# A change to a kernel

A Trainium2 kernel in Tile for eight cores. Each change is traced through the code before it is run; then its result is given, and at the end why.

## The inputs

From the reference program:

~~~python
kernel_name = 'mk_prb_d1_jaxref_r8_58298f'
_drawn_inputs = setup_float32
def setup_float32(seed: int=0):
    np.random.seed(seed)
    _w = jnp.asarray
    def _L0_attn_setup():
        import jax, jax.numpy as jnp
        import numpy as np
        N_HEAD = 16
        key = jax.random.key(0)
        k1, k2, k3, k4, k5 = jax.random.split(key, 5)
        B, T, C = (8, 256, 128)
        hs = C // N_HEAD
        return {'ids': jax.random.normal(k1, (B, T, C), dtype=jnp.float32), 'qkv_w': jax.random.normal(k2, (3 * hs, C), dtype=jnp.float32) * C ** (-0.5), 'qkv_b': jax.random.normal(k3, (3 * hs,), dtype=jnp.float32) * 0.02, 'proj_w': jax.random.normal(k4, (C, C), dtype=jnp.float32) * C ** (-0.5), 'proj_b': jax.random.normal(k5, (C,), dtype=jnp.float32) * 0.02}
    _L0_attn_in = _L0_attn_setup()
    def _L0_ffn_setup():
        import jax, jax.numpy as jnp
        import numpy as np
        B, T, D, FF, E, TOP_K = (4, 256, 128, 512, 8, 2)
        key = jax.random.key(0)
        k0, k1, k2, k3 = jax.random.split(key, 4)
        x = jax.random.normal(k0, (B, T, D), dtype=jnp.float32)
        router_w = jax.random.normal(k1, (E, D), dtype=jnp.float32) * D ** (-0.5)
        w1 = jax.random.normal(k2, (E, D, FF), dtype=jnp.float32) * D ** (-0.5)
        w2 = jax.random.normal(k3, (E, FF, D), dtype=jnp.float32) * FF ** (-0.5)
        return {'x': x, 'router_w': router_w, 'w1': w1, 'w2': w2}
    _L0_ffn_in = _L0_ffn_setup()
    _d = {'L0_attn_ids': _L0_attn_in['ids'], 'L0_attn_qkv_w': _L0_attn_in['qkv_w'], 'L0_attn_qkv_b': _L0_attn_in['qkv_b'], 'L0_attn_proj_w': _L0_attn_in['proj_w'], 'L0_attn_proj_b': _L0_attn_in['proj_b'], 'L0_ffn_router_w': _L0_ffn_in['router_w'], 'L0_ffn_w1': _L0_ffn_in['w1'], 'L0_ffn_w2': _L0_ffn_in['w2']}
    _x0 = _d['L0_attn_ids']
    _d['L0_attn_ids'] = jax.random.normal(jax.random.fold_in(jax.random.key(0), 1), (16, 256, 128), dtype=_x0.dtype)
    del _x0
    return _d
def setup_float32(seed=0):
    import zlib
    import numpy as np
    out = dict(_drawn_inputs(seed))
    spreads = {}
    factors = {'L0_attn_proj_b': 198.065,
     'L0_ffn_router_w': 8.0,
     'L0_ffn_w1': 7.826,
     'L0_ffn_w2': 7.146,
     'L0_attn_qkv_b': 2.726}
    for name, (base, spread) in spreads.items():
        noise = np.random.default_rng([zlib.crc32(name.encode()), seed]).standard_normal(out[name].shape)
        drawn = base * np.exp(spread * noise) if base else spread * noise
        out[name] = jnp.asarray(drawn.astype(out[name].dtype))
    for name, factor in factors.items():
        out[name] = (out[name] * factor).astype(out[name].dtype)
    return out
def setup_inputs():
    return {k: jnp.asarray(v).astype(jnp.bfloat16) for k, v in setup_float32(0).items()}
~~~

## The kernel

This version passes the check below.

~~~python
import numpy as np
import ml_dtypes
import concourse.bass as bass
from concourse import mybir
BF = mybir.dt.bfloat16
F32 = mybir.dt.float32
ALU = mybir.AluOpType
ACTF = mybir.ActivationFunctionType
AX = mybir.AxisListType
ET = mybir.EngineType
def input_shard_spec():
    return {"L0_attn_ids": (None, ("core_a", "core_b", "hbm"), None)}
def _consts():
    P = 128
    i = np.arange(P)
    b = np.arange(16)
    c1 = np.zeros((P, 288))
    c1[:, 0:128] = np.eye(P)
    c2 = c1[:, 128:]
    c2[:, 0:16] = (i % 16)[:, None] < b[None, :]
    c2[:, 16:32] = (i % 16)[:, None] == b[None, :]
    c2[:, 32:48] = (i // 8)[:, None] == b[None, :]
    c2[:, 48:52] = (i // 32)[:, None] == np.arange(4)[None, :]
    c2[:, 64:128] = np.broadcast_to((1024.0 * np.arange(8))[:, None], (8, 8)).reshape(64)
    def blk(n):
        return i[:, None] // n == i[None, :] // n
    cb = np.concatenate([
        blk(32) & (i[:, None] <= i[None, :]),
        blk(8) & (i[:, None] < i[None, :]),
        i[:, None] >= i[None, :],
        np.broadcast_to(np.arange(1, 65), (P, 64)),
    ], axis=1)
    perm = np.zeros((P, 2, 2, P), np.float32)
    for h in range(2):
        for u in range(2):
            perm[:, h, u, :] = 2 * i[:, None] + u - 128 * h == i[None, :]
    c3 = np.zeros((8, P, 9), np.float32)
    for pid in range(8):
        c3[pid, :, 0] = i // 16 < pid
        c3[pid, :, 1:9] = np.arange(8) < pid
    return (c1.astype(ml_dtypes.bfloat16), cb.astype(ml_dtypes.bfloat16), c3,
            perm.reshape(P, 512).astype(ml_dtypes.bfloat16))
def kernel(tc, ins, outs):
    nc = tc.nc
    x, out = ins["L0_attn_ids"], outs[0]
    qkv_w, qkv_b = ins["L0_attn_qkv_w"], ins["L0_attn_qkv_b"]
    proj_w, proj_b = ins["L0_attn_proj_w"], ins["L0_attn_proj_b"]
    rw, w1, w2 = ins["L0_ffn_router_w"], ins["L0_ffn_w1"], ins["L0_ffn_w2"]
    c1_np, cb_np, c3_np, perm_np = _consts()
    perm_d = nc.inline_tensor(perm_np, name="perm_d")
    cb_d = nc.inline_tensor(cb_np, name="cb_d")
    c1_d = nc.inline_tensor(c1_np, name="c1_d")
    c3_d = nc.inline_tensor(c3_np, name="c3_d")
    with (
        tc.sbuf_pool(name="sb", bufs=1) as sb,
        tc.sbuf_pool(name="hp", bufs=6) as hp,
        tc.psum_pool(name="pu", bufs=2) as pu,
        tc.psum_pool(name="py", bufs=2) as py,
        tc.psum_pool(name="ps", bufs=1) as ps,
        tc.psum_pool(name="pm", bufs=1) as pm,
        tc.manual_schedule(engines={ET.PE, ET.Activation, ET.DVE, ET.SP, ET.Pool}),
    ):
        xs = sb.tile([128, 4, 128], BF, name="xs")
        c12 = sb.tile([128, 288], BF, name="c12")
        ident, c2 = c12[:, 0:128], c12[:, 128:288]
        cb = sb.tile([128, 448], BF, name="cb")
        perm = sb.tile([128, 2, 2, 128], BF, name="perm")
        xsd = sb.tile([128, 2, 128], BF, name="xsd")
        c3 = sb.tile([128, 9], F32, name="c3")
        wsm = sb.tile([8, 4, 128], BF, name="wsm")
        pw = sb.tile([128, 128], BF, name="pw")
        w8a = sb.tile([128, 128], BF, name="w8a")
        nc.gpsimd.memset(w8a[:], 0.0)
        qb = sb.tile([1, 24], BF, name="qb")
        w1s = sb.tile([128, 8, 512], BF, name="w1s")
        w2s = sb.tile([128, 8, 512], BF, name="w2s")
        call = sb.tile([128, 8], BF, name="call")
        sall = sb.tile([128, 8, 8], F32, name="sall")
        every = [sb.tile([64, 16, 128], BF, name=f"every{t}") for t in range(2)]
        every.append(sb.tile([128, 8, 256], BF, name="every2"))
        nc.sync.dma_start(out=xs[:].rearrange("p t c -> p (t c)"),
                          in_=x[:, :, :].rearrange("b (q t) c -> (b q) (t c)", t=4))
        nc.sync.dma_start(out=c12[:], in_=c1_d[:, :])
        pid = nc.scalar.partition_id()
        nc.scalar.dma_start(out=c3[:], in_=c3_d[bass.ds(pid, 1), :, :].rearrange("o p f -> p (o f)"))
        nc.sync.dma_start(out=wsm[:, 3, :], in_=rw[:, :])
        nc.sync.dma_start(out=wsm[:, 0:3, :], in_=qkv_w[:, :].rearrange("(g r) c -> r g c", g=3))
        def load_w1(e):
            nc.sync.dma_start(out=w1s[:, e, :], in_=w1[e, :, :])
        def load_w2(e):
            nc.sync.dma_start(out=w2s[:, e, :], in_=w2[e, :, :].rearrange("(p k) d -> p (k d)", k=4))
        load_w1(0)
        load_w1(1)
        load_w2(0)
        nc.sync.dma_start(out=qb[:], in_=qkv_b[None, :])
        load_w2(1)
        load_w1(2)
        nc.sync.dma_start(out=cb[:], in_=cb_d[:, :])
        nc.sync.dma_start(out=pw[:], in_=proj_w[:, :])
        load_w1(3)
        load_w2(2)
        nc.sync.dma_start(out=w8a[8:9, :], in_=proj_b[None, :])
        load_w2(3)
        load_w1(4)
        load_w2(4)
        nc.sync.dma_start(out=perm[:].rearrange("p h u m -> p (h u m)"), in_=perm_d[:, :])
        load_w1(5)
        load_w2(5)
        xq = x[:, :, :].rearrange("b (q t) c -> (b q) t c", t=4)
        for h in range(2):
            nc.sync.dma_start(out=xsd[:, h, :], in_=xq[64 * h:64 * h + 64, 0:2, :])
        for e in (6, 7):
            load_w1(e)
            load_w2(e)
        bdi, bd8, low, slot = cb[:, 0:128], cb[:, 128:256], cb[:, 256:384], cb[:, 384:448]
        thr = c2[:, 64:128].rearrange("p (c e) -> p c e", c=8)
        eps = sb.tile([128, 1], F32, name="eps")
        nc.vector.memset(eps[:], 1e-5)
        ones = sb.tile([128, 256], BF, name="ones")
        nc.vector.memset(ones[:], 1.0)
        junk = sb.tile([128, 1], F32, name="junk")
        nc.scalar.activation(junk[:], eps[:], ACTF.Sqrt)
        zz = sb.tile([128, 8], F32, name="zz")
        nc.vector.memset(zz[:], 0.0)
        cx = sb.tile([128, 8], BF, name="cx")
        nc.vector.memset(cx[:], 0.0)
        cum = sb.tile([128, 4, 9], F32, name="cum")
        nc.vector.memset(cum[:], 0.0)
        ohT = sb.tile([128, 512], BF, name="ohT")
        vt = sb.tile([128, 4, 128], BF, name="vt")
        kr = sb.tile([128, 512], BF, name="kr")
        w8b = sb.tile([128, 128], BF, name="w8b")
        spre = sb.tile([128, 128], BF, name="spre")
        warm = pu.tile([128, 256], F32, name="warm", tag="up")
        misc = pm.tile([128, 512], F32, name="misc")
        def warm_up(n, w=256):
            for _ in range(n):
                nc.tensor.matmul(warm[:, 0:w], ones[:, 0:128], ones[:, 0:w], start=True, stop=True)
        warm_up(9)
        cc = tc.collective(replica_groups=[list(range(8))],
                           shared_outs=[call[:], sall[:]] + [t_[:] for t_ in every], sems=6)
        with cc as cc:
            st = sb.tile([128, 4, 6], F32, name="st")
            mv = sb.tile([128, 4, 2], F32, name="mv")
            std = sb.tile([128, 2], F32, name="std")
            ve = sb.tile([128, 2], F32, name="ve")
            mhalf = sb.tile([128, 2], F32, name="mhalf")
            nc.gpsimd.memset(mhalf[:], -0.5)
            for z in (vt[:].rearrange("p t c -> p (t c)"), kr[:], w8b[:], spre[:], ohT[:]):
                nc.gpsimd.memset(z, 0.0)
            nc.gpsimd.memset(ohT[0:9, :], 1.0)
            rstd = sb.tile([128, 4], F32, name="rstd")
            xn = sb.tile([128, 4, 128], BF, name="xn")
            xnT = sb.tile([128, 512], BF, name="xnT")
            xn4 = xnT[:].rearrange("c (p t) -> c t p", t=4)
            xnd = xnT[:].rearrange("c (p t) -> c p t", t=4)[:, :, 0:2]
            xT = sb.tile([128, 512], BF, name="xT")
            wTs = sb.tile([128, 4, 8], BF, name="wTs")
            def stats(ts):
                for t in ts:
                    nc.vector.bn_stats(out=st[:, t, :], in_=xs[:, t, :])
            def aggr(ts):
                for t in ts:
                    nc.vector.bn_aggr(out=mv[:, t, :], in_=st[:, t, :])
            def norm(ts):
                for t in ts:
                    nc.vector.tensor_scalar(xn[:, t, :], xs[:, t, :], mv[:, t, 0:1], rstd[:, t:t + 1],
                                            ALU.subtract, ALU.mult)
            def xn_transpose(b):
                xnT_ps = ps.tile([128, 256], BF, name="xnT_ps", tag="ps")
                for t in range(2):
                    nc.tensor.transpose(xnT_ps[:, t * 128:(t + 1) * 128], xn[:, 2 * b + t, :], ident)
                nc.vector.tensor_copy(xn4[:, 2 * b:2 * b + 2, :], xnT_ps[:].rearrange("c (u p) -> c u p", u=2))
            L16 = sb.tile([128, 16], BF, name="L16")
            nc.gpsimd.tensor_scalar(L16[:], c2[:, 16:32], c3[:, 0:1], None, ALU.mult)
            nc.gpsimd.tensor_tensor(L16[:], L16[:], c2[:, 0:16], ALU.add)
            Ls = sb.tile([128, 16, 8], BF, name="Ls")
            nc.gpsimd.tensor_copy(Ls[:], L16[:, :, None].to_broadcast([128, 16, 8]))
            stats((0, 1))
            aggr((0, 1))
            nc.scalar.activation(std[:], mv[:, 0:2, 1], ACTF.Sqrt, bias=eps[:])
            nc.scalar.activation(junk[:], eps[:], ACTF.Gelu)
            stats((2, 3))
            warm_up(3)
            xT_ps = pu.tile([128, 512], BF, name="xT_ps", tag="up")
            for t in range(4):
                nc.tensor.transpose(xT_ps[:, t * 128:(t + 1) * 128], xs[:, t, :], ident)
            warm_up(1)
            wT_ps = py.tile([128, 4, 8], BF, name="wT_ps", tag="y")
            for g in range(4):
                nc.tensor.transpose(wT_ps[:, g, :], wsm[:, g, :], ident[0:8, 0:8])
            warm_up(1, 128)
            nc.vector.reciprocal(rstd[:, 0:2], std[:])
            aggr((2,))
            norm((0, 1))
            nc.vector.tensor_copy(wTs[:], wT_ps[:])
            nc.vector.tensor_copy(xT[:], xT_ps[:])
            xn_transpose(0)
            aggr((3,))
            nc.vector.tensor_scalar(ve[:], mv[:, 2:4, 1], 1e-5, None, ALU.add)
            nc.gpsimd.tensor_tensor(rstd[:, 2:4], ve[:], mhalf[:], ALU.pow)
            wr = sb.tile([128, 2, 128], BF, name="wr")
            nc.gpsimd.tensor_copy(wr[:].rearrange("o g (b d) -> o g b d", b=16),
                                  wTs[:, 0:2, None, :].to_broadcast([128, 2, 16, 8]))
            units = ([((0, e), (1, e)) for e in range(5)] + [((2, e), (2, e + 1)) for e in (0, 2, 4, 6)] +
                     [((0, 5), (0, 6)), ((0, 7), (1, 5)), ((1, 6), (1, 7))])
            last = len(units) - 1
            ups, hs, ys, bank = {}, {}, {}, {}
            slots = sb.tile([128, 64, 16], BF, name="slots")
            nc.gpsimd.tensor_copy(slots[:], slot[:, :, None].to_broadcast([128, 64, 16]))
            xg = [sb.tile([128, 4, 2, 64], BF, name=f"xg{j}") for j in range(2)]
            S = sb.tile([128, 64, 16], BF, name="S")
            wS = [sb.tile([128, 4, 2, 64], BF, name=f"wS{j}") for j in range(2)]
            PT = sb.tile([128, 8, 128], BF, name="PT")
            yb = [sb.tile([128, 2, 128], BF, name=f"yb{j}") for j in range(4)]
            def up(u):
                ups[u] = pu.tile([128, 1024], F32, name="up", tag="up")
                both = units[u][0][1] == units[u][1][1]
                for j, (t, e) in enumerate(units[u][:1] if both else units[u]):
                    w1v = w1s[:, e, :].rearrange("d (p k) -> d k p", k=4)
                    n = 256 if both else 128
                    if both:
                        rhs = xnd
                    elif t < 2:
                        rhs = xnd[:, 64 * t:64 * t + 64, :]
                    else:
                        rhs = xg[e // 4][:, e % 4, :, :].rearrange("d t s -> d (t s)")
                    for k in range(4):
                        o = (j * 4 + k) * n
                        nc.tensor.matmul(ups[u][:, o:o + n], w1v[:, k, :], rhs, start=True, stop=True)
            def gel(u):
                hs[u] = hp.tile([128, 1024], BF, name="h")
                p = ups.pop(u)
                if u == last:
                    nc.scalar.activation(hs[u][:, 0:512], p[:, 0:512], ACTF.Gelu)
                    nc.scalar.activation(hs[u][:, 512:1024], p[:, 512:1024], ACTF.Gelu)
                else:
                    nc.scalar.activation(hs[u][:], p[:], ACTF.Gelu)
            def down(u):
                if u % 2 == 0 or u > 3:
                    bank[0] = py.tile([128, 2, 2, 128], F32, name="y", tag="y")
                ys[u] = bank[0][:, u % 2, :, :]
                y = [ys[u][:, 0, :], ys[u][:, 1, :]]
                if u == last:
                    y2 = ps.tile([128, 128], F32, name="y2", tag="ps")
                    y[1] = y2[:]
                h = hs.pop(u)
                both = units[u][0][1] == units[u][1][1]
                for j, (t, e) in enumerate(units[u]):
                    for k in range(4):
                        o = k * 256 + j * 128 if both else (j * 4 + k) * 128
                        nc.tensor.matmul(y[j], h[:, o:o + 128], w2s[:, e, k * 128:(k + 1) * 128],
                                         start=(k == 0), stop=(k == 3))
                if units[u][0][0] < 2:
                    ys[u] = y
            acc = sb.tile([128, 2, 128], F32, name="acc")
            res = sb.tile([128, 4, 128], BF, name="res")
            W = sb.tile([128, 2, 8], F32, name="W")
            Wd = sb.tile([128, 2, 8], F32, name="Wd")
            at = sb.tile([128, 4, 128], F32, name="at")
            def accum(u):
                if units[u][0][0] == 2:
                    nc.vector.tensor_copy(yb[units[u][0][1] // 2][:], ys.pop(u))
                    return
                for (t, e), y in zip(units[u], ys.pop(u)):
                    w = Wd[:, t, e:e + 1]
                    if e == 0:
                        nc.vector.tensor_scalar(acc[:, t, :], y, w, None, ALU.mult)
                    else:
                        dst = res if e == 7 else acc
                        nc.vector.scalar_tensor_tensor(dst[:, t, :], y, w, acc[:, t, :], ALU.mult, ALU.add)
            def combine(u):
                for j, (_, e) in enumerate(units[u]):
                    for t in range(2):
                        nc.tensor.matmul(cts[t], PT[64 * t:64 * t + 64, e, :], yb[e // 2][64 * t:64 * t + 64, j, :],
                                         start=(e == 0), stop=(e == 7), skip_group_check=True)
            def send(i, t, b0, b1):
                n = 16 if t < 2 else 8
                src = res[:, t, :] if t < 2 else res[:, 2:4, :].rearrange("p u c -> p (u c)")
                dst = every[t][8 * b0:8 * b1, :, :]
                cc.remote_dma_broadcast_einops(dst, src[n * b0:n * b1, :], remote_sem=cc.sems[i],
                                               repeat="R (b i) f -> S (b R) i f", sizes={"i": n})
                cc.wait_inc(cc.sems[i], 16, acquire=[dst])
                ob = 8 * t if t < 2 else 0
                ov = out[ob + b0:ob + b1, :, :].rearrange("b (r q t) c -> (b r) q t c", r=8, t=4)
                ov = ov[:, :, 0:2, :] if t < 2 else ov[:, :, 2:4, :]
                nc.sync.dma_start(out=ov.rearrange("p q t c -> p q (t c)"),
                                  in_=dst.rearrange("p (q t) c -> p q (t c)", q=8))
            lg_ps = misc[:, 0:40].rearrange("p (t e) -> p t e", t=5)
            nc.tensor.matmul(lg_ps[:, 4, :], ones[:, 0:128], wTs[:, 3, :], start=True, stop=True)
            warm_up(1)
            for t in range(4):
                nc.tensor.matmul(lg_ps[:, t, :], xT[:, t * 128:(t + 1) * 128], wTs[:, 3, :],
                                 start=True, stop=True)
            warm_up(1, 128)
            up(0)
            up(1)
            ssum = sb.tile([128, 8], F32, name="ssum")
            nc.vector.tensor_copy(ssum[:], lg_ps[:, 4, :])
            lg = sb.tile([128, 4, 8], F32, name="lg")
            ms = sb.tile([128, 4, 8], F32, name="ms")
            nc.vector.tensor_tensor(ms[:], mv[:, :, 0:1].to_broadcast([128, 4, 8]),
                                    ssum[:, None, :].to_broadcast([128, 4, 8]), ALU.mult)
            nc.vector.tensor_tensor(lg[:], lg_ps[:, 0:4, :], ms[:], ALU.subtract)
            srt = sb.tile([128, 4, 8], F32, name="srt")
            for t in range(4):
                nc.vector.max(out=srt[:, t, :], in_=lg[:, t, :])
            dd = sb.tile([128, 4], F32, name="dd")
            nc.vector.tensor_tensor(dd[:], srt[:, :, 0], srt[:, :, 1], ALU.subtract)
            mask = sb.tile([128, 4, 8], BF, name="mask")
            nc.vector.tensor_tensor(mask[:], lg[:], srt[:, :, 1:2].to_broadcast([128, 4, 8]), ALU.is_ge)
            nc.vector.tensor_tensor(dd[:], dd[:], rstd[:], ALU.mult)
            norm((2, 3))
            filler = py.tile([128, 256], F32, name="filler", tag="y")
            def fill(n):
                for _ in range(n):
                    nc.tensor.matmul(filler[:], ones[:, 0:128], ones[:], start=True, stop=True)
            fill(3)
            cnt_ps = misc[0:16, 40:48]
            for t in range(4):
                nc.tensor.matmul(cnt_ps, c2[:, 32:48], mask[:, t, :],
                                 start=(t == 0), stop=(t == 3))
            cnt = sb.tile([16, 8], BF, name="cnt")
            nc.vector.tensor_copy(cnt[:], cnt_ps)
            cc.remote_dma_broadcast_einops(call[:], cnt[:], remote_sem=cc.sems[0], repeat="R b e -> S (R b) e")
            cc.wait_inc(cc.sems[0], 16, acquire=[call[:]])
            th = sb.tile([128, 4], F32, name="th")
            gel(0)
            nc.scalar.activation(th[:], dd[:], ACTF.Tanh, scale=0.5)
            gel(1)
            up(2)
            gel(2)
            xn_transpose(1)
            qbr = sb.tile([1, 2, 128], BF, name="qbr")
            nc.gpsimd.tensor_copy(qbr[:].rearrange("o g (b d) -> o g b d", b=16),
                                  qb[:, 0:16].rearrange("o (g d) -> o g d", g=2)[:, :, None, :]
                                  .to_broadcast([1, 2, 16, 8]))
            m1 = sb.tile([128, 4, 8], F32, name="m1")
            nc.vector.tensor_tensor(m1[:], lg[:], srt[:, :, 0:1].to_broadcast([128, 4, 8]), ALU.is_ge)
            kv4 = misc[:, 64:128].rearrange("p (t c) -> p t c", t=4)
            nc.tensor.matmul(kv4, ones[0:1, 0:128], qb[:, None, 8:24].to_broadcast([1, 4, 16]),
                             start=True, stop=False, skip_group_check=True)
            for t in range(4):
                nc.tensor.matmul(kv4[:, t, :], xnT[:, t * 128:(t + 1) * 128], wTs[:, 1:3, :],
                                 start=False, stop=(t == 3), skip_group_check=True)
            for g in range(2):
                nc.tensor.matmul(misc[:, 128 + g:129 + g], qbr[:, g, :], ones[0:1, 0:1], start=True, stop=True,
                                 skip_group_check=True)
            k_ps = ps.tile([128, 512], F32, name="k_ps", tag="ps")
            nc.tensor.matmul(k_ps[:], wr[:, 1, :], xnT[:], start=True, stop=True)
            up(3)
            nc.vector.scalar_tensor_tensor(m1[:], m1[:], 2.0, mask[:], ALU.mult, ALU.subtract)
            nc.vector.tensor_copy(vt[:, :, 0:8], kv4[:, :, 8:16])
            kx = sb.tile([128, 4, 4, 8], BF, name="kx")
            nc.vector.tensor_tensor(kx[:], kv4[:, :, None, 0:8].to_broadcast([128, 4, 4, 8]),
                                    c2[:, None, 48:52, None].to_broadcast([128, 4, 4, 8]), ALU.mult)
            qkb = sb.tile([128, 2], F32, name="qkb")
            nc.vector.tensor_copy(qkb[:], misc[:, 128:130])
            nc.scalar.activation(kr[0:8, :], k_ps[0:8, :], ACTF.Identity, bias=qkb[0:8, 1:2])
            gel(3)
            st_ps = misc[:, 136:144]
            for t in range(4):
                nc.tensor.matmul(st_ps[32 * t:32 * t + 32, :], kx[:, t, :, :], vt[:, t, 0:8],
                                 start=True, stop=True)
            wt = sb.tile([128, 4, 8], F32, name="wt")
            nc.vector.scalar_tensor_tensor(wt[:], m1[:], 0.5, th[:, :, None].to_broadcast([128, 4, 8]),
                                           ALU.mult, ALU.mult)
            nc.vector.scalar_tensor_tensor(wt[:], mask[:], 0.5, wt[:], ALU.mult, ALU.add)
            nc.vector.tensor_tensor_scan(cx[:, 1:8], call[:, 0:7], zz[:, 0:7], 0.0, ALU.add, ALU.add)
            pos_ps = misc[:, 144:176].rearrange("p (t e) -> p t e", t=4)
            def pos_mm(t0, t1, lhsT, rhs, start=False):
                if len(rhs.shape) == 2:
                    rhs = rhs[:, None, :].to_broadcast([128, t1 - t0, 8])
                nc.tensor.matmul(pos_ps[:, t0:t1, :], lhsT, rhs, start=start, stop=False, skip_group_check=True)
            for t in range(4):
                pos_mm(0, 4, bd8, mask[:, t, :], t == 0)
            for t in range(3):
                pos_mm(t + 1, 4, ident, mask[:, t, :])
            pos_mm(0, 4, Ls[:].rearrange("p b i -> p (b i)"), call[:])
            nc.tensor.matmul(pos_ps, ones[:, 0:128], cx[:, None, :].to_broadcast([128, 4, 8]),
                             start=False, stop=True, skip_group_check=True)
            with nc.allow_low_precision("bf16 weights feed a bf16 matmul"):
                nc.vector.reduce_sum(w8b[:, 0:8], pw[:].rearrange("c (h d) -> c d h", d=8), axis=AX.X)
            stt = sb.tile([128, 8], F32, name="stt")
            nc.vector.tensor_copy(stt[:], st_ps)
            cc.remote_dma_broadcast_einops(sall[:], stt[:], remote_sem=cc.sems[1], repeat="R p f -> S p R f")
            cc.wait_inc(cc.sems[1], 16, acquire=[sall[:]])
            ge = [sb.tile([128, 2, 8, 8], F32, name=f"ge{j}") for j in range(2)]
            for t in (2, 0):
                nc.vector.tensor_tensor(ge[t // 2][:], pos_ps[:, t:t + 2, None, :].to_broadcast([128, 2, 8, 8]),
                                        thr[:, None, :, :].to_broadcast([128, 2, 8, 8]), ALU.is_ge)
            for t in (2, 0):
                nc.vector.tensor_tensor(ge[t // 2][:], ge[t // 2][:],
                                        wt[:, t:t + 2, None, :].to_broadcast([128, 2, 8, 8]), ALU.mult)
            for t in (2, 0):
                nc.vector.reduce_sum(cum[:, t:t + 2, 0:8], ge[t // 2][:], axis=AX.X)
            Wb = sb.tile([128, 2, 8], BF, name="Wb")
            nc.vector.tensor_tensor(W[:], cum[:, 2:4, 0:8], cum[:, 2:4, 1:9], ALU.subtract)
            nc.vector.tensor_tensor(Wb[:], cum[:, 0:2, 0:8], cum[:, 0:2, 1:9], ALU.subtract)
            cm = sb.tile([128, 8, 2], BF, name="cm")
            nc.vector.tensor_scalar(cm[:], W[:].rearrange("p t c -> p c t"), 0.0, None, ALU.is_gt)
            down(0)
            up(4)
            q_ps = ps.tile([128, 512], F32, name="q_ps", tag="ps")
            nc.tensor.matmul(q_ps[:], wr[:, 0, :], xnT[:], start=True, stop=True)
            rk_ps = misc[:, 192:208]
            nc.tensor.matmul(rk_ps, low, cm[:].rearrange("p c t -> p (c t)"), start=True, stop=True)
            wd_ps = misc[:, 176:192].rearrange("p (h e) -> p h e", h=2)
            for h in range(2):
                for u in range(2):
                    nc.tensor.matmul(wd_ps[:, h, :], perm[:, h, u, :], Wb[:, u, :], start=(u == 0), stop=(u == 1))
            down(1)
            qr = sb.tile([128, 512], BF, name="qr")
            nc.scalar.activation(qr[:], q_ps[:], ACTF.Identity, bias=qkb[:, 0:1])
            qx = sb.tile([128, 512], BF, name="qx")
            nc.gpsimd.tensor_tensor(qx[:].rearrange("p (b i) -> p b i", b=16),
                                    qr[:].rearrange("p (b i) -> p b i", b=16),
                                    c2[:, 32:48, None].to_broadcast([128, 16, 32]), ALU.mult)
            gel(4)
            rv = sb.tile([128, 16], BF, name="rv")
            nc.vector.tensor_tensor(rv[:], rk_ps, cm[:].rearrange("p c t -> p (c t)"), ALU.mult)
            nc.vector.tensor_tensor(S[:], slots[:], rv[:, None, :].to_broadcast([128, 64, 16]), ALU.is_equal)
            Sv = S[:].rearrange("p s (c t) -> p c t s", t=2)
            for j in range(2):
                nc.gpsimd.tensor_tensor(wS[j][:], Sv[:, 4 * j:4 * j + 4, :, :],
                                        W[:, :, 4 * j:4 * j + 4].rearrange("p t c -> p c t")[:, :, :, None]
                                        .to_broadcast([128, 4, 2, 64]), ALU.mult)
            nc.vector.tensor_copy(Wd[:], wd_ps)
            y0 = ys.pop(0)
            for t in range(2):
                nc.scalar.activation(acc[:, t, :], y0[t], ACTF.Copy, scale=Wd[:, t, 0:1])
            sm = sb.tile([128, 8, 8], F32, name="sm")
            nc.vector.tensor_tensor(sm[:], sall[:], c3[:, 1:9, None].to_broadcast([128, 8, 8]), ALU.mult)
            with nc.allow_low_precision("bf16 state feeds a bf16 matmul"):
                nc.vector.reduce_sum(spre[:, 0:8], sm[:].rearrange("p r v -> p v r"), axis=AX.X)
            accum(1)
            down(2)
            xg_ps = pu.tile([128, 8, 2, 64], F32, name="xg_ps", tag="up")
            for c in (0, 4):
                for t in range(2):
                    nc.tensor.matmul(xg_ps[:, c:c + 4, t, :], xn[:, 2 + t, :], Sv[:, c:c + 4, t, :],
                                     start=True, stop=True, skip_group_check=True)
            for j in range(2):
                nc.scalar.copy(xg[j][:], xg_ps[:, 4 * j:4 * j + 4, :, :])
            wei_ps = ps.tile([128, 4, 128], F32, name="wei_ps", tag="ps")
            for t in range(4):
                nc.tensor.matmul(wei_ps[:, t, :], kr[:, t * 128:(t + 1) * 128], qr[:, t * 128:(t + 1) * 128],
                                 start=True, stop=True)
            down(3)
            wei = sb.tile([128, 4, 128], BF, name="wei")
            nc.vector.tensor_tensor(wei[:], wei_ps[:], bdi[:, None, :].to_broadcast([128, 4, 128]), ALU.mult)
            down(4)
            up(5)
            gel(5)
            accum(2)
            w8_ps = ps.tile([128, 128], BF, name="w8_ps", tag="ps")
            nc.tensor.transpose(w8_ps[:], w8b[:], ident)
            nc.vector.tensor_copy(w8a[0:8, :], w8_ps[0:8, :])
            accum(3)
            accum(4)
            oh_ps = ps.tile([128, 512], F32, name="oh_ps", tag="ps")
            nc.tensor.matmul(oh_ps[:], spre[:], qx[:], start=True, stop=False, skip_group_check=True)
            for t in range(4):
                nc.tensor.matmul(oh_ps[:, t * 128:(t + 1) * 128], vt[:, t, :], wei[:, t, :],
                                 start=False, stop=(t == 3), skip_group_check=True)
            oh_ps = oh_ps[0:8, :]
            oh3 = oh_ps.rearrange("v (p t) -> v p t", t=4)
            nc.scalar.copy(ohT[0:8, 0:256].rearrange("v (p u) -> v p u", u=2), oh3[:, :, 0:2])
            nc.scalar.copy(ohT[0:8, 256:512].rearrange("v (u p) -> v u p", u=2),
                           oh3[:, :, 2:4].rearrange("v p u -> v u p"))
            up(6)
            gel(6)
            down(5)
            accum(5)
            at_ps = ps.tile([128, 4, 128], F32, name="at_ps", tag="ps")
            for t in range(4):
                nc.tensor.matmul(at_ps[:, t, :], ohT[:, t * 128:(t + 1) * 128], w8a[:], start=True, stop=True)
            nc.vector.tensor_tensor(at[:, 0:2, :], at_ps[:, 0:2, :], xsd[:], ALU.add)
            nc.vector.tensor_tensor(at[:, 2:4, :], at_ps[:, 2:4, :], xs[:, 2:4, :], ALU.add)
            up(7)
            gel(7)
            down(6)
            accum(6)
            pt_ps = ps.tile([128, 8, 128], BF, name="pt_ps", tag="ps")
            for c in range(8):
                nc.tensor.transpose(pt_ps[:, c, :], wS[c // 4][:, c % 4, :, :].rearrange("p t s -> p (t s)"), ident)
            up(8)
            gel(8)
            nc.vector.tensor_copy(PT[:], pt_ps[:])
            down(7)
            accum(7)
            nc.vector.tensor_tensor(acc[:], acc[:], at[:, 0:2, :], ALU.add)
            up(9)
            gel(9)
            down(8)
            accum(8)
            up(10)
            gel(10)
            ct_ps = ps.tile([128, 128], F32, name="ct_ps", tag="ps")
            cts = [ct_ps[:], misc[:, 384:512]]
            for u in range(5, 9):
                combine(u)
            for t in range(2):
                nc.vector.tensor_tensor(res[:, 2 + t, :], cts[t], at[:, 2 + t, :], ALU.add)
            send(2, 2, 0, 16)
            down(9)
            accum(9)
            up(11)
            gel(11)
            down(10)
            accum(10)
            send(3, 0, 0, 8)
            down(11)
            accum(11)
            send(4, 1, 0, 4)
            send(5, 1, 4, 8)
~~~

## The check

Each version is built for the chip and then run in the instruction-level simulator with its race detector on. The run must end, and the outputs must be finite and agree with the reference within bounds. A version can fail by a data race, a semaphore race, a deadlock, NaN or inf, wrong values, a read of memory that it has not written, or a refusal by the build. The simulator fills memory that was never written with NaN and refuses most reads of bytes that still belong to an earlier tile. Tile gives a tile its slot at its first write; tiles of one tag take their slots in the order in which the code first writes them, while other ready work may be reordered; a deadlock over slots is found when the kernel is built. The race detector takes semaphore waits and drains, with what follows from them, as order. Queue order serves between TensorE's matmuls and transposes, except in the row-tile case below; on another engine it does not order a compute instruction's write after an earlier compute instruction's read, whatever the distance. It also counts as data races, when nothing orders them, two engines on one PSUM bank and 32-partition quadrant, reads included; two matmuls from different row tiles of one tiling mode into one bank and quadrant; and two Pool instructions in which different Q7 cores both read or both write the same 16 partitions, the cores being counted from each operand's start partition. A wait on an engine's compute instruction covers its earlier compute instructions. Most reads of SBUF or PSUM bytes last written under another tensor's name are refused, padding included.

## Change 1, to the kernel above

~~~diff
--- before.py
+++ after.py
@@ -229,7 +229,7 @@
                         o = (j * 4 + k) * n
                         nc.tensor.matmul(ups[u][:, o:o + n], w1v[:, k, :], rhs, start=True, stop=True)
             def gel(u):
-                hs[u] = hp.tile([128, 1024], BF, name="h")
+                hs[u] = hp.tile([128, 1024], BF, name="h", tag="h")
                 p = ups.pop(u)
                 if u == last:
                     nc.scalar.activation(hs[u][:, 0:512], p[:, 0:512], ACTF.Gelu)
@@ -429,10 +429,14 @@
             y0 = ys.pop(0)
             for t in range(2):
                 nc.scalar.activation(acc[:, t, :], y0[t], ACTF.Copy, scale=Wd[:, t, 0:1])
+            most = sb.tile([1, 1], F32, name="most")
+            nc.vector.reduce_max(most[:], rk_ps[0:1, :], axis=AX.X)
+            over = sb.tile([1, 1], mybir.dt.int32, name="over")
             sm = sb.tile([128, 8, 8], F32, name="sm")
             nc.vector.tensor_tensor(sm[:], sall[:], c3[:, 1:9, None].to_broadcast([128, 8, 8]), ALU.mult)
             with nc.allow_low_precision("bf16 state feeds a bf16 matmul"):
                 nc.vector.reduce_sum(spre[:, 0:8], sm[:].rearrange("p r v -> p v r"), axis=AX.X)
+            nc.vector.tensor_scalar(over[:], most[:], 64.0, None, ALU.is_gt)
             accum(1)
             down(2)
             xg_ps = pu.tile([128, 8, 2, 64], F32, name="xg_ps", tag="up")
@@ -477,6 +481,25 @@
                 nc.tensor.matmul(at_ps[:, t, :], ohT[:, t * 128:(t + 1) * 128], w8a[:], start=True, stop=True)
             nc.vector.tensor_tensor(at[:, 0:2, :], at_ps[:, 0:2, :], xsd[:], ALU.add)
             nc.vector.tensor_tensor(at[:, 2:4, :], at_ps[:, 2:4, :], xs[:, 2:4, :], ALU.add)
+            full = nc.values_load(over[0:1, 0:1], engines=[ET.PE, ET.Activation, ET.DVE], min_val=0, max_val=1,
+                                  skip_runtime_bounds_check_because="over is 0 or 1")
+            with tc.If(full > 0):
+                for t in range(2):
+                    for e in range(8):
+                        f_ps = pu.tile([128, 4, 128], F32, name="f_ps", tag="up")
+                        fh = hp.tile([128, 4, 128], BF, name="fh", tag="h")
+                        fy = py.tile([128, 128], F32, name="fy", tag="y")
+                        w1v = w1s[:, e, :].rearrange("d (p k) -> d k p", k=4)
+                        for k in range(4):
+                            nc.tensor.matmul(f_ps[:, k, :], w1v[:, k, :], xn4[:, 2 + t, :], start=True, stop=True)
+                        nc.scalar.activation(fh[:], f_ps[:], ACTF.Gelu)
+                        for k in range(4):
+                            nc.tensor.matmul(fy[:], fh[:, k, :], w2s[:, e, k * 128:(k + 1) * 128],
+                                             start=(k == 0), stop=(k == 3))
+                        nc.vector.scalar_tensor_tensor(at[:, 2 + t, :], fy[:], W[:, t, e:e + 1], at[:, 2 + t, :],
+                                                       ALU.mult, ALU.add)
+                for j in range(2):
+                    nc.vector.memset(wS[j][:], 0.0)
             up(7)
             gel(7)
             down(6)
~~~

### Trace

1. The diff, hunk by hunk.
 - `gel`: the tile `h` gets `tag="h"` in pool `hp` (6 slots).
 - After the `acc` activations: new `most` [1,1] F32, and a `reduce_max` over `rk_ps[0:1, :]`, which is `misc` columns 192 to 207 (pool `pm`). New `over` [1,1] int32.
 - After the `spre` reduction: `over = most > 64`, on DVE.
 - Before `up(7)`: `values_load` of `over` onto PE, Activation and DVE, then `tc.If(full > 0)`. Its body makes 16 trips over `f_ps` (tag "up"), `fh` (tag "h") and `fy` (tag "y"), updates `at[:, 2:4, :]`, and memsets `wS[0]` and `wS[1]`.

2. Does `reduce_max` read what it should, from written bytes? `nc.tensor.matmul(rk_ps, low, cm...)` writes `misc[:, 192:208]` on all 128 partitions, so row 0 is written. `low` is `i[:, None] >= i[None, :]`, hence output row 0 sums all 128 partitions: the token count per (c, t), 16 columns. `rv` multiplies ranks and `slots` runs 1 to 64, so a count above 64 is exactly an overflow. The output [1,1] matches a reduction of [1,16] over X.

3. Is that PSUM read legal, and does it share a bank with another engine? The Trainium skill's PSUM page gives VectorE PSUM reads and makes two engines on one bank and quadrant an error. `misc` is read nearby only by DVE (`rv`, the `Wd` copy). The next PE writes to `misc` are `cts[1]` in `combine`, much later and in the same tile, so tracked as a dependency. The ACT reads just before are of `y0` in pool `py`, another bank. This closes.

4. `over`: F32 in SBUF compared with an immediate gives 1.0 or 0.0, converted to int32 on write. `over` is written under its own name before `values_load` reads the same four bytes. Between `most` and its reader lie `sm` and `spre`; the read after write on DVE is a tracked dependency on `most`. All three engines named in `engines` load the register, and the body uses only PE (matmul), Activation (Gelu) and DVE (`scalar_tensor_tensor`, `memset`). No Pool or SP instruction sits in the body, so none runs without the register.

5. Shapes and PSUM space. `f_ps` is 4x128 F32 = 2 KiB, one bank, inside an "up" slot of 4 KiB (two banks). Each `f_ps[:, k, :]` matmul writes 512 bytes, inside one bank, with `start=True`. The later `start` clears bits only, not data, and those groups have one matmul each. `fy` is 512 bytes in a "y" slot of 2 KiB. Totals stay 2x2 + 2x1 + 1 + 1 = 8 banks. `fh` is 1 KiB in a 2 KiB `h` slot; nothing grows beyond `most` and `over`.

6. Do the slots suffice when the block is reached? Tag "up": `up(6)` was read by `gel(6)`, and `up(7)` is still unwritten, so both slots come free. The body takes 16 tiles in turn, each read by its own Gelu before release. Tag "y": `down(5)` wrote a fresh bank, read by `accum(5)`; `down(6)` lies after. `y4` was read by `accum(4)`. Both slots come free, and each `fy` is read by its own DVE instruction.

7. Tag "h": `h0` to `h5` were consumed by `down(0)` to `down(5)`. `h6` was written by `gel(6)` and is read by `down(6)`, after the block. So one slot is held across the block and five remain. Trip 1 takes a free slot, trip 5 the fifth, and trip 6 one released by an earlier trip's down matmuls. Would trip 6 need the slot of `h6`? Only with strict rotation: `h6` reuses the first slot, and the sixth `fh` would come round to it and wait on `down(6)`, behind the block. Slots come from a pool of free ones, and trips 1 to 5 release theirs inside the block. On that rule no cycle forms.

8. Arithmetic if taken. `xn4[:, 2 + t, :]` is the normalised tile for token group 2+t, [128 d, 128 tokens], written by `xn_transpose(1)`. `w1v[:, k, :]` and `w2s[:, e, k*128:...]` are the operands that `up` and `down` use. `fy` is [token, d], scaled by `W[:, t, e:e+1]` and added into `at[:, 2+t, :]`, whose rows are the same tokens. `wS` zeroed makes `PT` zero, so `combine` adds nothing on top: no double count. The last trip, t=1 e=7, fits all index ranges.

9. If not taken: `at` and `wS` keep their earlier values, the passing path. Which case do the inputs meet? The kernel above drops tokens past rank 64 and passes, so overflow is not indicated; both paths give right values anyway.

10. Ordering across the block. `memset(wS[j])` on DVE follows Pool's `wS` writes and precedes the PE transposes into `pt_ps`; `at` in the body follows the DVE adds from `at_ps` and precedes the `res` adds. The suspicion is that waits placed inside a skipped body vanish for later readers, for instance for `w1s[:, 7, :]`, `wS` or `at`. Tile schedules the block as one unit and generates all its semaphores; the lines that settle the skipped path are in the builder, left out. No printed line omits a dependency.

11. Does the wait for the block depend on anything behind it? `w1s` and `w2s` for 6 and 7 are issued on SP before the collective, waiting on no later instruction. `over` comes from DVE work already ahead. The `send` calls all follow the block. Cores may branch differently, but the body holds no remote transfer or collective wait, so that only delays a peer.

12. Weighing. The riskiest new access is `fh` with `h6` live across the block, closed by allocation from free slots with five left over. Next is the skipped path of the conditional, which rests on Tile's own bookkeeping. Values, banks, shapes and engines trace clean. The forecast is a pass, with the leftover risk on a slot deadlock or on a skipped wait.

Verdict before the run: it passes the check (chance of passing: 66 in 100).

### Result

The version deadlocked.

~~~text
concourse.bass_interp.DeadlockException: Deadlock detected!
Tile fh_551 (needed by I-549, BassTileConditionalBlock from kernel.py::486) is waiting for a slot of tag 'h' of pool 'hp' (bufs=6); only 1 of that tag's slots is held (by h_525), but this control-flow block can't start until as many are free as its body uses.
If the tiles on a line above must be live at the same time, raise bufs= for their tag or give some of them another tag.
Core 0, ins I-761, InstMatmult from kernel.py::230 deadlocked waiting for instruction I-549, BassTileConditionalBlock from kernel.py::486 to start in instruction I-761
Core 0, ins I-761, InstMatmult from kernel.py::230 deadlocked waiting for instruction I-748, InstMatmult from kernel.py::494 to start in instruction I-761
Core 0, ins I-762, InstMatmult from kernel.py::230 deadlocked waiting for instruction I-761, InstMatmult from kernel.py::230 to start in instruction I-762
Core 0, ins I-762, InstMatmult from kernel.py::230 deadlocked waiting for instruction I-748, InstMatmult from kernel.py::494 to start in instruction I-762
Core 0, ins I-763, InstMatmult from kernel.py::230 deadlocked waiting for instruction I-761, InstMatmult from kernel.py::230 to start in instruction I-763
Core 0, ins I-764, InstMatmult from kernel.py::230 deadlocked waiting for instruction I-748, InstMatmult from concourse/kerne
~~~

## Trying a fix

The message says `fh_551`, first of the block `I-549`, waits on tag "h" of `hp` (bufs=6), where only `h_525` holds a slot, yet the block cannot start until as many are free as its body uses. The body writes 16 `fh` tiles, so it likely asks for all 6. `h_525` is likely the tile of `gel(6)`, the one `h` live there; its reader `down(6)` follows the block, as do the stuck matmuls of line 230 (`up(7)`). The message is cut after that. Sharing `tag="h"` in the `fh` line set this off. A repair can keep `h` tiles out of the block's demand. A separate tag does so without reordering `down(6)`. Tags "up" and "y" need no mending: `gel(6)` and `accum(5)` read their last tiles before the block.

~~~diff
--- before.py
+++ after.py
@@ -488,5 +488,5 @@
                     for e in range(8):
                         f_ps = pu.tile([128, 4, 128], F32, name="f_ps", tag="up")
-                        fh = hp.tile([128, 4, 128], BF, name="fh", tag="h")
+                        fh = hp.tile([128, 4, 128], BF, name="fh", tag="fh")
                         fy = py.tile([128, 128], F32, name="fy", tag="y")
                         w1v = w1s[:, e, :].rearrange("d (p k) -> d k p", k=4)
~~~

No `fh` is live outside the block, so all six slots of the new tag are free at its start, and `h` of `gel(6)` can stay held for `down(6)`. The new tag adds 6 x 1 KiB per partition of SBUF, well inside the space; PSUM stays at 8 banks. What remains is a fault the build stopped short of: the register load, the skipped body's dependencies, or a race on `at` or `wS`. A pass is more likely than not. Chance of passing: 82 in 100.

The patched version passed the check.

The run confirms that a tag of its own for `fh` lets the build finish and the check pass; the patched version was not run on a chip. The patch cures the fault, keeps the whole change and gives up 6 KiB of SBUF per partition. The run does not show whether the body was executed. Moving `down(6)` and `accum(6)` before the block is another place to mend, which was not run.

## Why change 1 failed

The rule comes from the message: a control-flow block does not start until as many slots of a tag are free as its body uses. A slot that the body itself would release later does not count at the entry. Six slots were therefore too few, although one alone was held. By the printed order that one is the tile of `gel(6)`: only the matmuls of `down(6)` read it, and they stand behind the block, so the block and `down(6)` wait for each other.

Before the change these lines were protected because no block stood between `gel(6)` and `down(6)`. Each `h` tile asked for one slot at its own first write, and the `down` calls in between released the earlier ones.

On a chip. The build stops while the instructions are being ordered, so no program exists and nothing reaches a chip.

The trace in hindsight. Step 7 went wrong. It found the right facts and even drew the cycle, then closed with "Slots come from a pool of free ones, and trips 1 to 5 release theirs inside the block. On that rule no cycle forms." That releases inside the body could feed its own later tiles, with five slots enough to enter, was assumed.

Step 10 itself says that the block is scheduled as one unit, which should have prompted a test of the whole demand at entry: 16 tiles over `bufs=6`, against five free slots. The order `gel(6)`, `with tc.If(full > 0)`, `up(7)`, `down(6)` was printed.

Step 11 asked whether the wait for the block depends on anything behind it, and its answer left out the slot of `h6`. Step 12 repeated the error with "five left over". Step 6 reached a sound result for "up" and "y", though it argued trip by trip in the same way; the patched version leaves both tags as they were and passes. No second fault showed.

To carry over. When tiles inside a `tc.If` share a tag with tiles outside, count the free slots of that tag at the block's entry against what the whole body uses, up to `bufs`. A tile written before the block and last read after it can stop the block from starting.
